# A change to a kernel

A Trainium2 kernel in raw Bass. Each change is traced through the code before it is run; then its result is given, and at the end why.

## The inputs

From the reference program:

~~~python
kernel_name = 'mk_seq_postln_d1_jaxref_r8_f9eae1'
_drawn_inputs = setup_inputs
def setup_inputs(seed: int=0):
    np.random.seed(seed)
    _w = jnp.asarray
    def _L0_attn_setup():
        import jax, jax.numpy as jnp
        import numpy as np
        import math
        B, S, HID = (2, 500, 128)
        H, W, STRIDE = (16, 64, 32)
        D = HID // H
        key = jax.random.key(seed)
        ks = jax.random.split(key, 10)
        std = 0.02
        inp = {'hidden_states': jax.random.normal(ks[0], (B, S, HID), dtype=jnp.float32), 'Wq': jax.random.normal(ks[1], (HID, HID), dtype=jnp.float32) * std, 'bq': jnp.zeros((HID,), dtype=jnp.float32), 'Wk': jax.random.normal(ks[2], (HID, HID), dtype=jnp.float32) * std, 'bk': jnp.zeros((HID,), dtype=jnp.float32), 'Wv': jax.random.normal(ks[3], (HID, HID), dtype=jnp.float32) * std, 'bv': jnp.zeros((HID,), dtype=jnp.float32), 'Wo': jax.random.normal(ks[4], (HID, HID), dtype=jnp.float32) * std, 'bo': jnp.zeros((HID,), dtype=jnp.float32), 'pos_bias': jax.random.normal(ks[5], (H, W, W), dtype=jnp.float32) * std}
        return inp
    _L0_attn_in = _L0_attn_setup()
    def _L0_ffn_setup():
        import jax, jax.numpy as jnp
        import numpy as np
        TOP_K = 2
        key = jax.random.key(seed)
        k0, k1, k2, k3, k4 = jax.random.split(key, 5)
        B, S, D, H, E = (4, 256, 128, 256, 8)
        x = jax.random.normal(k0, (B, S, D), dtype=jnp.float32)
        router_w = jax.random.normal(k1, (E, D), dtype=jnp.float32) * D ** (-0.5)
        w_gate = jax.random.normal(k2, (E, D, H), dtype=jnp.float32) * D ** (-0.5)
        w_up = jax.random.normal(k3, (E, D, H), dtype=jnp.float32) * D ** (-0.5)
        w_down = jax.random.normal(k4, (E, H, D), dtype=jnp.float32) * H ** (-0.5)
        return {'x': x, 'router_w': router_w, 'w_gate': w_gate, 'w_up': w_up, 'w_down': w_down}
    _L0_ffn_in = _L0_ffn_setup()
    _d = {'L0_attn_hidden_states': _L0_attn_in['hidden_states'], 'L0_attn_Wq': _L0_attn_in['Wq'], 'L0_attn_bq': _L0_attn_in['bq'], 'L0_attn_Wk': _L0_attn_in['Wk'], 'L0_attn_bk': _L0_attn_in['bk'], 'L0_attn_Wv': _L0_attn_in['Wv'], 'L0_attn_bv': _L0_attn_in['bv'], 'L0_attn_Wo': _L0_attn_in['Wo'], 'L0_attn_bo': _L0_attn_in['bo'], 'L0_attn_pos_bias': _L0_attn_in['pos_bias'], 'L0_ffn_router_w': _L0_ffn_in['router_w'], 'L0_ffn_w_gate': _L0_ffn_in['w_gate'], 'L0_ffn_w_up': _L0_ffn_in['w_up'], 'L0_ffn_w_down': _L0_ffn_in['w_down']}
    _x0 = _d['L0_attn_hidden_states']
    _d['L0_attn_hidden_states'] = jax.random.normal(jax.random.fold_in(jax.random.key(seed), 1), (32, 256, 128), dtype=_x0.dtype)
    del _x0
    return _d
def setup_inputs(seed=0):
    import zlib
    import numpy as np
    out = dict(_drawn_inputs(seed))
    spreads = {'L0_attn_bq': (0.0, 0.8),
     'L0_attn_bk': (0.0, 2.0),
     'L0_attn_bv': (0.0, 0.1),
     'L0_attn_bo': (0.0, 0.1)}
    factors = {'L0_attn_Wq': 7.716, 'L0_attn_Wk': 7.525, 'L0_attn_pos_bias': 26.638}
    for name, (base, spread) in spreads.items():
        noise = np.random.default_rng([zlib.crc32(name.encode()), seed]).standard_normal(out[name].shape)
        drawn = base * np.exp(spread * noise) if base else spread * noise
        out[name] = jnp.asarray(drawn.astype(out[name].dtype))
    for name, factor in factors.items():
        out[name] = (out[name] * factor).astype(out[name].dtype)
    return out
~~~

## The kernel

This version passes the check below. Parts that the changes do not touch are left out, as marked.

~~~python
from contextlib import ExitStack
import math
import concourse.bass as bass
from concourse import mybir
F32 = mybir.dt.float32
F32R = mybir.dt.float32r
F16 = mybir.dt.float16
BF16 = mybir.dt.bfloat16
U32 = mybir.dt.uint32
I32 = mybir.dt.int32
ALU = mybir.AluOpType
ACT = mybir.ActivationFunctionType
AX_X = mybir.AxisListType.X
P = 128
B, S, DM = 32, 256, 128
H, W, STRIDE = 16, 64, 32
D = DM // H
E, HID = 8, 256
WIDE = DM + E
EPS = 1e-5
EULER = 2.718281828459045
SCALE = 1.0 / float(D) ** 0.5
STEPS = B // 2
TOK = 2 * S
TT = TOK // P
CHUNKS = B * S // TOK
HALF = 256
HT = HALF // P
N_TOK = B * S
TOP = 2
ROW = DM + 2
PARTS = N_TOK // HALF
REGION = N_TOK + HALF
FULL = TOP * N_TOK // HALF
SPARE = E - 1
SLOT_CHUNKS = FULL + SPARE
KNOWN = STEPS - 4
FIRST = ((KNOWN + 1) * TOP * TOK - E * (HALF - 1) + HALF - 1) // HALF
REST = SLOT_CHUNKS - FIRST
AHEAD = CHUNKS
XBUF = 8
HBUF = 4
RBUF = 8
WBUF = 3
LATE = 2
G = 4
C = 4
BY_POOL = (4, 7, 10, 13)
UNITS = [(0, 64), (128, 192), (256, 320), (384, 448), (32, 96), (160, 416), (288, 352)]
NU = len(UNITS)
SHARES = [(1.0, 0.5), (0.5, 0.5), (0.5, 1.0 / 3.0), (2.0 / 3.0, 1.0)]
TURNS = NU + 2
def share(first_token):
    w = (first_token % S) // STRIDE
    return 0 if w == 0 else 3 if w == 6 else 2 if w == 5 else 1
def place(j, g):
    return 8 * (j // 2) + 2 * g + j % 2
def build(nc, x, wq, bq, wk, bk, wv, bv, wo, bo, bias, bias_t, rw_t, wg, wu, wd, out):
    scratch = nc.dram_tensor("scratch", (2, 2, 4, C, D * G, TOK), F16, kind="Internal").ap()
    slots = nc.dram_tensor("slots", (E * REGION + SPARE * HALF, ROW), F32, kind="Internal").ap()
    results = nc.dram_tensor("results", (TOP * N_TOK + (E + SPARE) * HALF, DM), F32, kind="Internal").ap()
    results_steps = results[0:TOP * N_TOK, :].rearrange("(i p t c) d -> i p (t c d)", t=TT, p=P, c=TOP)
    x_steps = x.rearrange("b s d -> (b s) d").rearrange("(i t p) d -> i p t d", t=TT, p=P)
    out_steps = out.rearrange("b s d -> (b s) d").rearrange("(i p t) d -> i p (t d)", t=TT, p=P)
    with ExitStack() as ctx:
        def sb(name, shape, dt=F32):
            return ctx.enter_context(nc.sbuf_tensor(name, shape, dt))
        def sem(name):
            return ctx.enter_context(nc.semaphore(name))
        both = ctx.enter_context(nc.psum_tensor("both", [P, 2, 512], F32))
        bank = [both[:, i, :] for i in range(2)]
        quarter_ps = both[:, :, :].rearrange("p b (h c) -> p (b h) c", h=2)
        score_ps = ctx.enter_context(nc.psum_tensor("score_ps", [P, 2, 512], F32))
        scoret_ps = ctx.enter_context(nc.psum_tensor("scoret_ps", [P, 2, 512], F32))
        o_ps = ctx.enter_context(nc.psum_tensor("o_ps", [P, 512], F32))
        ctx_ps = ctx.enter_context(nc.psum_tensor("ctx_ps", [P, 512], F32))
        ident = sb("ident", [P, P])
        fold_f = sb("fold_f", [P, P])
        fold = sb("fold", [P, P], F16)
        half = sb("half", [P, P], BF16)
        diag = sb("diag", [P, 2, 4, 64])
        minus_half = sb("minus_half", [P, TT])
        w_q, w_k = (sb(n, [P, P]) for n in ("w_q", "w_k"))
        w_v, w_o = (sb(n, [P, WIDE]) for n in ("w_v", "w_o"))
        b_oc = sb("b_oc", [P, 1])
        r_sums = sb("r_sums", [P, 2, E])
        b_q, b_k, b_v, b_qs = (sb(n, [P, 1]) for n in ("b_q", "b_k", "b_v", "b_qs"))
        b_o = sb("b_o", [P, P])
        bias_hl = sb("bias_hl", [P, 2, 1024], F16)
        wgu_sb = sb("wgu_sb", [P, E, 2, 2 * HID])
        wd_sb = sb("wd_sb", [P, E, 2, P])
        lane = sb("lane", [P, E])
        counts = sb("counts", [P, 2, E])
        rows_sb = sb("rows_sb", [P, 2, TOP, TT, ROW])
        slot_at = sb("slot_at", [P, 2, TOP * TT], U32)
        fill_at = sb("fill_at", [P, E], I32)
        result_at = [sb(f"result_at{n}", [P, HT], U32) for n in range(RBUF)]
        expert_at, first_at = sb("expert_at", [P, SLOT_CHUNKS], I32), sb("first_at", [P, SLOT_CHUNKS], I32)
        attention = ExitStack()
        def sb(name, shape, dt=F32):
            return attention.enter_context(nc.sbuf_tensor(name, shape, dt))
        x_sb = sb("x_sb", [P, 2, TT, P])
        xb_sb = sb("xb_sb", [P, 2, TT, P])
        xt_sb = sb("xt_sb", [P, 2, TOK])
        qk_f = sb("qk_f", [P, 2, TOK])
        qk_hl = sb("qk_hl", [P, 2, 2, TOK], F16)
        v_sb = sb("v_sb", [P, 2, NU, H, 2, D + 1])
        neg_max = sb("neg_max", [P, 2, 2, NU, H // 2])
        maxt_sb = sb("maxt_sb", [NU * H, P], BF16)
        max_rows = sb("max_rows", [P, NU * H // 2, 64], BF16)
        prob = sb("prob", [P, 2, 1024])
        recip = sb("recip", [P, 8, 2])
        o_sb = sb("o_sb", [P, 2, 2, 8, D])
        ctxt_sb = sb("ctxt_sb", [P, TOK])
        res = sb("res", [P, TT, P])
        stats = sb("stats", [P, TT, 6])
        mean_var = sb("mean_var", [P, TT, 2])
        ve = sb("ve", [P, TT])
        rstd = sb("rstd", [P, TT])
        shift1 = sb("shift1", [P, TT])
        tri = sb("tri", [P, P], BF16)
        ones = sb("ones", [P, P], BF16)
        euler = sb("euler", [P, TOP * TT])
        x_logit, sum_logit = sb("x_logit", [P, 2, TT, E]), sb("sum_logit", [P, TT, E])
        mean_logit = sb("mean_logit", [P, TT, E])
        logit, top = sb("logit", [P, TT, E]), sb("top", [P, TT, E])
        top_at = sb("top_at", [P, TT, E], U32)
# ... lines 128 to 142 left out
        blocks = products_in.enter_context(nc.sbuf_tensor("blocks", [P, 2, 2, G, 4, TOK], F16))
        stack = products_in.enter_context(nc.sbuf_tensor("stack", [P, 2, 2, G, TOK], F16))
# ... lines 145 to 154 left out
        fill = sb("fill", [P, E, HT, ROW])
        early, wide, turned = [0], [0], [0]
        qk_free = qk_f[:, :, :].rearrange("p n t -> p (n t)")
        hl_free = qk_hl[:, :, :, :].rearrange("p n h t -> p (n h t)").bitcast(F32)
        xt_free = xt_sb[:, 0, :]
        region, marks, upto, number = (reuse(qk_free, early, *n) for n in ((E,), (E, PARTS), (E, E), (FIRST, E)))
        taken, full, cum, jump, ahead, rem, rise = (reuse(qk_free, early, E) for _ in range(7))
        first_of = reuse(qk_free, early, E + 1)
        over, at_most, summed = (reuse(hl_free, wide, *n) for n in ((E, PARTS), (E, E), (E, E)))
        past = reuse(hl_free, wide, FIRST, E)
        jumps = reuse(xt_free, turned, FIRST, E)
        first_f, expert_k = (reuse(xt_free, turned, FIRST) for _ in range(2))
        expert_f, expert_of, used, unused, spare_at, spare_of, at_f = (reuse(hl_free, wide, REST) for _ in range(7))
        rows_made = sem("rows_made")
        chain, neg_done, expo_done = sem("chain"), sem("neg_done"), sem("expo_done")
        wo_ps1, wo_turned, sums_made, r_ps, r_ready = sem("wo_ps1"), sem("wo_turned"), sem("sums_made"), sem("r_ps"), sem("r_ready")
        rank_ps, scattered = sem("rank_ps"), [sem(f"scattered{n}") for n in range(2)]
        qk_in, bqk_in, consts_in = sem("qk_in"), sem("bqk_in"), sem("consts_in")
        ident_made, v_cleared = sem("ident_made"), sem("v_cleared")
        bias_in = sem("bias_in")
        made = sem("made")
        first_constants = sem("first_constants")
        constants = sem("constants")
        bqs_ready = sem("bqs_ready")
        dve_made = sem("dve_made")
        x_in = sem("x_in")
        xt_ps = sem("xt_ps")
        xt_ready = sem("xt_ready")
        qk_ps, qk_copied = sem("qk_ps"), sem("qk_copied")
        v_ps, v_copied = sem("v_ps"), sem("v_copied")
        halves = sem("halves")
        xb_ready = sem("xb_ready")
        scratched = sem("scratched")
        w_turned = sem("w_turned")
        s_stacked = sem("s_stacked")
        t_stacked = sem("t_stacked")
        cleared = sem("cleared")
        rows_cleared = sem("rows_cleared")
        s_ready, max_done = sem("s_ready"), sem("max_done")
        maxt_ps, maxt_ready, rows_in = sem("maxt_ps"), sem("maxt_ready"), sem("rows_in")
        st_ready, exp_done, pv_done = sem("st_ready"), sem("exp_done"), sem("pv_done")
        recip_done, norm_done = sem("recip_done"), sem("norm_done")
        ctx_done, ctxt_ready, wo_ps = sem("ctx_done"), sem("ctxt_ready"), sem("wo_ps")
        res_done, stats_done, mv_done = sem("res_done"), sem("stats_done"), sem("mv_done")
        ve_done, rstd_done, x1_done = sem("ve_done"), sem("rstd_done"), sem("x1_done")
        shift1_done = sem("shift1_done")
        w_in, rw_in = sem("w_in"), sem("rw_in")
        w_high, w_low, w_ready = sem("w_high"), sem("w_low"), sem("w_ready")
        load_in, xt2_ps = [sem(f"load_in{n}") for n in range(XBUF)], sem("xt2_ps")
        x_high, x_low = sem("x_high"), sem("x_low")
        tables, table_at, filled, made_tables = sem("tables"), sem("table_at"), sem("filled"), sem("made_tables")
# ... lines 206 to 214 left out
        N_QK, N_CONST = 2, 4
        LINKS = 16
        def after(eng, semaphore, count):
            if not isinstance(count, int) or count > 0:
                eng.wait_ge(semaphore, count)
        def settle(eng):
            eng.nop(nofuse=True)
        def there(k):
            return not isinstance(k, int) or k < STEPS
        def all_steps(eng, step):
            for i in range(STEPS):
                step(i, i % 2, i == 0, i == STEPS - 1)
        def scratch_free(eng, k):
            after(eng, s_stacked, 80 * (k - 1))
            settle(eng)
            after(eng, t_stacked, 80 * (k - 1))
            settle(eng)
        def store_half(eng, k, par, n, copies=range(C)):
            eng.wait_ge(halves, 4 * k + 2 * n + 2)
            eng.nop(nofuse=True)
            for c in copies:
                part = c % 2 if n == 0 else c // 2
                eng.dma_start(scratch[par, n, :, c, :, :].rearrange("j r t -> r j t"),
                              qk_hl[:, n, part, :]).then_inc(scratched, 16)
        def block_in(eng, par, n, j, signal):
            eng.dma_start(blocks[32 * j:32 * j + 32, par, 1 - n, :, j, :],
                          scratch[par, 1 - n, j].rearrange("c (d g) t -> (c d) g t", g=G)).then_inc(signal, 16)
# ... lines 242 to 246 left out
        def scatter(k, n):
            nc.gpsimd.indirect_dma_start(slots, bass.IndirectOffsetOnAxis(ap=slot_at[:, k % 2, n:n + 1], axis=0),
                                         rows_sb[:, k % 2, n // TT, n % TT, :], None).then_inc(scattered[k % 2], 16)
        def ranks_ps(k):
            return bank[1 if there(k + 2) else 0][:, HALF:2 * HALF]
        def residual_ps(k):
            if there(k + 1):
                return [(quarter_ps[:, :, 0:WIDE], 0, TT)]
            return [(bank[0][:, 0:3 * WIDE].rearrange("p (t c) -> p t c", c=WIDE), 0, 3),
                    (o_ps[:, HALF:HALF + WIDE].unsqueeze(1), 3, TT)]
        def table_value(eng, table, s, largest):
            return eng.value_load(table[0:1, s:s + 1], min_val=0, max_val=largest)
        def turned_scores(i, u):
            return scoret_ps if there(i + 1) or u % 2 == 0 else score_ps
        def turned_ps(s):
            return bank[1 if s < 2 * HT * HBUF or s % 2 else 0][:, 0:HALF]
        attention.close()
        def sb(name, shape, dt=F32):
            return ctx.enter_context(nc.sbuf_tensor(name, shape, dt))
        total_sb = sb("total_sb", [P, 4, TT, DM])
        stats2, mv2 = sb("stats2", [P, 2, TT, 6]), sb("mv2", [P, 4, TT, 2])
        ve2, rstd2, shift2 = sb("ve2", [P, TT]), sb("rstd2", [P, 4, TT]), sb("shift2", [P, 4, TT])
        y_sb = sb("y_sb", [P, 4, TT, DM])
        with nc.Block() as block:
            @block.sync
            def _(sp):
                def load(k, par):
                    after(sp, xt_ps, k)
                    settle(sp)
                    after(sp, xb_ready, k - 1)
                    settle(sp)
                    sp.dma_start(x_sb[:, par, :, :], x_steps[k]).then_inc(x_in, 16)
                load(0, 0)
                for n, src in enumerate((wq, wk)):
                    sp.dma_start(qk_f[:, n, 0:P], src).then_inc(qk_in, 16)
                for dst, src in ((b_q, bq), (b_k, bk)):
                    sp.dma_start(dst[:, :], src.rearrange("(j r a) -> r j a", j=4, a=1),
                                 allow_slow_non_contiguous=True).then_inc(bqk_in, 16)
                for dst, src in ((w_v, wv), (w_o, wo)):
                    sp.dma_start(dst[:, 0:DM], src).then_inc(consts_in, 16)
                sp.dma_start(b_v[:, :], bv.rearrange("(p a) -> p a", a=1)).then_inc(consts_in, 16)
                sp.dma_start(b_o[:, :], bo.rearrange("(a d) -> a d", a=1).to_broadcast([P, DM])).then_inc(consts_in, 16)
                sp.dma_start(w_v[:, DM:WIDE], rw_t).then_inc(rw_in, 16)
                sp.dma_start(b_oc[:, :], bo.rearrange("(p a) -> p a", a=1)).then_inc(rw_in, 16)
                for n, src in ((0, bias), (1, bias_t)):
                    for rows in (0, 64):
                        sp.dma_start(prob[rows:rows + 64, n, :], src).then_inc(bias_in, 16)
                def halves_out(k, par):
                    scratch_free(sp, k)
                    store_half(sp, k, par, 0)
                    store_half(sp, k, par, 1, range(2))
                def landed(k):
                    sp.wait_ge(scratched, 16 * 2 * C * (k + 1))
                    settle(sp)
                def stacks(k, par, n, signal, js=range(4)):
                    after(sp, signal, 80 * k)
                    settle(sp)
                    if isinstance(k, int) and k < 2:
                        sp.wait_ge(cleared, k + 1)
                        settle(sp)
                    sp.dma_start(stack[:, par, n, :, :],
                                 scratch[par, n].rearrange("j c (d g) t -> (j c d) g t", g=G)).then_inc(signal, 16)
                    for j in js:
                        block_in(sp, par, n, j, signal)
                def stacks_s(k, par):
                    after(sp, s_ready, NU * (k - 1))
                    settle(sp)
                    stacks(k, par, 0, s_stacked)
                def stacks_t(k, par):
                    after(sp, st_ready, NU * (k - 1))
                    settle(sp)
                    stacks(k, par, 1, t_stacked)
                def weights():
                    sp.dma_start(wgu_sb[:, :, 1, 0:HID], wg.rearrange("e d h -> d e h")).then_inc(w_in, 16)
                    sp.dma_start(wgu_sb[:, :, 1, HID:2 * HID], wu.rearrange("e d h -> d e h")).then_inc(w_in, 16)
                    sp.dma_start(wd_sb[:, :, :, :], wd.rearrange("e (n p) d -> p e n d", p=P)).then_inc(w_in, 16)
                def rows(k):
                    after(sp, st_ready, NU * k)
                    settle(sp)
                    sp.wait_ge(maxt_ready, k + 1)
                    settle(sp)
                    for a in range(2):
                        sp.dma_start(max_rows[a:a + 65:64, :, :], maxt_sb[:, 64 * a:64 * a + 64]).then_inc(rows_in, 16)
                def step(i, par, first, last):
                    if there(i + 1):
                        stacks_t(i + 1, 1 - par)
                    if there(i + 2):
                        halves_out(i + 2, par)
                    if there(i + 2):
                        landed(i + 2)
                        stacks_s(i + 2, par)
                    if there(i + 3):
                        load(i + 3, 1 - par)
                    if there(i + 1):
                        rows(i + 1)
                load(1, 1)
                store_half(sp, 0, 0, 0)
                landed(0)
                stacks(0, 0, 0, s_stacked, range(2))
                stacks_t(0, 0)
                load(2, 0)
                store_half(sp, 1, 1, 0)
                landed(1)
                stacks_s(1, 1)
                sp.wait_ge(rows_cleared, 1)
                rows(0)
                weights()
                all_steps(sp, step)
                def spare_fills():
                    sp.wait_ge(fill_made, 2)
                    settle(sp)
                    for n in range(SPARE):
                        at = E * REGION + n * HALF
                        sp.dma_start(slots[at:at + HALF, :].rearrange("(p t) c -> p t c", p=P),
                                     fill[:, n, :, :]).then_inc(filled, 16)
                def expert_fills():
                    sp.wait_ge(fill_made, 3)
                    sp.wait_ge(tables_begun, 1)
                    settle(sp)
                    for e in range(E):
                        at = sp.value_load(fill_at[0:1, e:e + 1], min_val=REGION * e, max_val=REGION * e + N_TOK)
                        sp.dma_start(slots[bass.ds(at, HALF), :].rearrange("(p t) c -> p t c", p=P),
                                     fill[:, e, :, :]).then_inc(filled, 16)
                def slots_in(s):
                    after(sp, scaled, s + 1 - XBUF)
                    settle(sp)
# ... lines 373 to 396 left out
                    sp.wait_ge(y_out[n], 16 * CHUNKS // 4)
            @block.gpsimd
            def _(pool):
                count = [0]
                def link(ins):
                    count[0] += 1
                    ins.then_inc(made, 1)
                    pool.wait_ge(made, count[0])
                link(pool.memset(ident[:, :], 0.0))
                link(pool.affine_select(out=ident[:, :], in_=ident[:, :], compare_op=ALU.not_equal, fill=1.0, base=0,
                                        pattern=[[-1, P]], channel_multiplier=1))
                pool.memset(minus_half[:, :], -0.5).then_inc(ident_made, 1)
                link(pool.memset(fold_f[:, :], 0.0))
                for base in (0, 64, -64):
                    link(pool.affine_select(out=fold_f[:, :], in_=fold_f[:, :], compare_op=ALU.not_equal, fill=1.0,
                                            base=base, pattern=[[-1, P]], channel_multiplier=1))
                link(pool.tensor_copy(fold[:, :], fold_f[:, :]))
                windows = half[:, :].rearrange("p (a q) -> p a q", a=2)
                link(pool.memset(half[:, :], 0.0))
                link(pool.affine_select(out=windows, in_=windows, compare_op=ALU.not_equal, fill=1.0, base=0,
                                        pattern=[[-1, 2], [0, 64]], channel_multiplier=1))
                pool.affine_select(out=windows, in_=windows, compare_op=ALU.not_equal, fill=1.0, base=-64,
                                   pattern=[[-1, 2], [0, 64]], channel_multiplier=1).then_inc(first_constants, 1)
                pool.wait_ge(first_constants, 1)
                def add_bias(k, par):
                    pool.wait_ge(x_in, 16 * (k + 1))
                    after(pool, res_done, k - 1)
                    settle(pool)
                    pool.tensor_tensor(xb_sb[:, par, :, :], x_sb[:, par, :, :],
                                       b_o[:, :].unsqueeze(1).to_broadcast([P, TT, P]), ALU.add).then_inc(xb_ready, 1)
                def split(k, ns=range(2)):
                    after(pool, scratched, 16 * 2 * C * k)
                    for n in ns:
                        pool.wait_ge(qk_copied, 2 * k + n + 1)
                        settle(pool)
                        pool.tensor_copy(qk_hl[:, n, 0, :], qk_f[:, n, :]).then_inc(halves, 1)
                        pool.wait_ge(halves, 4 * k + 2 * n + 1)
                        pool.tensor_tensor(qk_hl[:, n, 1, :], qk_f[:, n, :], qk_hl[:, n, 0, :], ALU.subtract).then_inc(halves, 1)
                def deviation(k):
                    pool.wait_ge(mv_done, k + 1)
                    settle(pool)
                    pool.tensor_scalar(ve[:, :], mean_var[:, :, 1], EPS, None, ALU.add).then_inc(ve_done, 1)
                    pool.wait_ge(ve_done, k + 1)
                    after(pool, x1_done, k)
                    settle(pool)
                    pool.tensor_tensor(rstd[:, :], ve[:, :], minus_half[:, :], ALU.pow).then_inc(rstd_done, 1)
                def powers(k):
                    pool.wait_ge(neg_done, k + 1)
                    settle(pool)
                    pool.tensor_tensor(expo[:, :], euler[:, :], neg_top[:, :], ALU.pow).then_inc(expo_done, 1)
                def table_constants():
                    pool.wait_ge(halves, 4 * STEPS)
                    settle(pool)
                    pool.iota(region, pattern=[[REGION, E]], base=0, channel_multiplier=0,
# ... lines 451 to 470 left out
                def behind(i, u):
                    pool.wait_ge(pv_done, NU * i + u + 1)
                    settle(pool)
                def step(i, par, first, last):
                    if last:
                        make_fill()
                    if i >= 3:
                        pool.wait_ge(st_ready, NU * i + 1)
                        settle(pool)
                        scatter(i - 3, NU)
                    if last:
                        deviation(i - 1)
                    if there(i + 2):
                        split(i + 2)
                    if i >= 2:
                        routed(i - 2)
                        behind(i, 1)
                        scatter(i - 2, 0)
                    if there(i + 1):
                        add_bias(i + 1, 1 - par)
                    if not (first or last):
                        deviation(i - 1)
                    if i >= 2:
                        scatter(i - 2, 1)
                        if last:
                            behind(i, 2)
                            scatter(i - 2, 2)
                            scatter(i - 2, 3)
                        else:
                            for u in range(2, 4):
                                behind(i, u)
                                scatter(i - 2, u)
                    if not first:
                        powers(i - 1)
                    if i == STEPS - 3:
                        table_constants()
                    if last:
                        for n in range(TT, TOP * TT):
                            scatter(i - 2, n)
                        routed(i - 1)
                        for n in range(TOP * TT):
                            scatter(i - 1, n)
                    elif i >= 2:
                        for u in range(4, NU):
                            behind(i, u)
                            scatter(i - 2, u)
# ... lines 517 to 546 left out
                for s in range(SLOT_CHUNKS):
# ... lines 548 to 550 left out
                    if s == 4:
                        powers(STEPS - 1)
                    if 14 <= s < 14 + 2 * TOP * TT and s % 2 == 0:
                        if s == 14:
                            routed(STEPS - 1)
# ... lines 556 to 572 left out
            def _(act):
# ... lines 574 to 577 left out
                def xt_copy(k, par):
                    act.wait_ge(xt_ps, k + 1)
                    after(act, v_ps, k - 1)
                    act.copy(xt_sb[:, par, :], bank[1][:, :]).then_inc(xt_ready, 1)
                def qk_copy(k):
                    for n, (b, s) in enumerate(((b_qs, SCALE), (b_k, 1.0))):
                        act.wait_ge(qk_ps, 2 * k + n + 1)
                        after(act, halves, 4 * k - 2 + 2 * n)
                        act.activation(qk_f[:, n, :], bank[n][:, :], ACT.Identity, bias=b[:, :], scale=s).then_inc(qk_copied, 1)
                def values_of(par, units, quarter, a, src, tiles, rows=32):
                    dst = slice(32 * quarter, 32 * quarter + rows)
                    return act.copy(v_sb[dst, par, units, :, a, 0:D],
                                    quarter_ps[32 * src:32 * src + rows, tiles, 0:P].rearrange("p t (h d) -> p t h d", d=D))
                def v_copy(k, par, part):
                    if part == 0:
                        act.wait_ge(v_ps, k + 1)
                        after(act, pv_done, NU * (k - 1))
                        act.copy(x_logit[:, k % 2, :, :], quarter_ps[:, :, DM:WIDE])
                        for a in range(2):
                            values_of(par, slice(0, TT), 2 * a, a, 2 * a, slice(0, TT), 64)
                    elif part == 1:
                        for quarter in range(2):
                            values_of(par, slice(TT, NU), quarter, 0, quarter + 1, slice(0, 3))
                    else:
                        values_of(par, slice(4, 7, 2), 2, 1, 3, slice(0, 3, 2))
                        values_of(par, slice(4, 7, 2), 3, 1, 0, slice(1, 4, 2))
                        values_of(par, slice(5, 6), 2, 1, 1, slice(3, 4))
                        values_of(par, slice(5, 6), 3, 1, 2, slice(3, 4)).then_inc(v_copied, 1)
                def router_sums():
                    act.wait_ge(r_ps, 1)
                    act.copy(w_o[:, DM:WIDE], o_ps[:, 0:E])
                    act.copy(r_sums[:, :, :].rearrange("p a e -> p (a e)"), o_ps[:, E:3 * E]).then_inc(r_ready, 1)
                def norm(k, ts):
                    if ts[0] == 0:
                        act.wait_ge(shift1_done, k + 1)
                        after(act, scattered[k % 2], 16 * TOP * TT * (k // 2))
                        settle(act)
                    for t in ts:
                        last = act.activation(rows_sb[:, k % 2, 0, t, 0:DM], res[:, t, :], ACT.Identity,
                                              bias=shift1[:, t:t + 1], scale=rstd[:, t:t + 1])
                    if ts[-1] == TT - 1:
                        last.then_inc(x1_done, 1)
                def ctx_copy(k):
                    act.wait_ge(ctx_done, NU * (k + 1))
                    after(act, wo_ps, k)
                    act.activation(ctxt_sb[:, :], ctx_ps[:, :], ACT.Identity, bias=b_v[:, :], scale=1.0).then_inc(ctxt_ready, 1)
                def step(i, par, first, last):
                    if not first:
                        ctx_copy(i - 1)
                    for u in range(NU):
                        act.wait_ge(st_ready, NU * i + u + 1)
                        after(act, pv_done, NU * i + u - 1)
                        act.activation(prob[:, (par + u) % 2, :], turned_scores(i, u)[:, :, :].rearrange("p b c -> p (b c)"),
                                       ACT.Exp).then_inc(exp_done, 1)
                        if u == 0 and first:
                            xt_copy(2, 0)
                        if u == (1 if first else 0) and there(i + 2):
                            qk_copy(i + 2)
                        if 2 <= u < 5 and there(i + 1):
                            v_copy(i + 1, 1 - par, u - 2)
                        if u == 3 and there(i + 2):
                            scratch_free(act, i + 2)
                            store_half(act, i + 2, par, 1, range(2, C))
                        if u in ((2, 3) if last else (5, 6)) and not first:
                            norm(i - 1, (0, 1) if u in (2, 5) else (2, 3))
                        if u == 5 and 4 <= i < 4 + E:
                            weights_high(i - 4)
                        if u == 5 and last:
                            act.wait_ge(w_low, E)
                            act.wait_ge(tables, 1)
                            weights_in(0, expert_of(0))
                    if there(i + 3):
                        xt_copy(i + 3, 1 - par)
                def weights_high(e):
                    if e == 0:
                        act.wait_ge(w_in, 48)
                    act.copy(wgu_sb[:, e, 0, :].bitcast(F32R), wgu_sb[:, e, 1, :]).then_inc(w_high, 1)
                def expert_of(s):
                    return table_value(act, expert_at, s, E - 1)
                def weights_in(s, e):
                    after(act, up_ps, s + 1 - WBUF)
                    settle(act)
                    act.copy(w_slot[:, s % WBUF, :, :], wgu_sb[:, e, :, :]).then_inc(w_ready, 1)
                def high(s):
                    act.wait_ge(xt2_ps, s + 1)
                    after(act, up_ps, s + 1 - HBUF)
                    settle(act)
                    act.copy(x_hi[:, s % HBUF, :], turned_ps(s)).then_inc(x_high, 1)
                def silu(s):
                    act.wait_ge(gate_ps, s + 1)
                    after(act, h_done, s - 1)
                    act.activation(silu_sb[:, s % 2, :], (score_ps, scoret_ps)[s % 2][:, 0, :], ACT.Silu).then_inc(silu_done, 1)
# ... lines 670 to 673 left out
                qk_copy(0)
                store_half(act, 0, 0, 1)
                xt_copy(1, 1)
                act.wait_ge(cleared, 1)
# ... lines 678 to 684 left out
                for part in range(3):
                    v_copy(0, 0, part)
                store_half(act, 1, 1, 1)
                act.wait_ge(wo_ps1, 1)
                act.copy(ctxt_sb[:, 0:P], o_ps[:, HALF:HALF + P]).then_inc(wo_turned, 1)
# ... lines 690 to 720 left out
            def _(dve):
                def clear(par):
                    dve.memset(blocks[:, par, :, :, :, :].rearrange("p n g j t -> p (n g j t)").bitcast(F32),
                               0.0).then_inc(cleared, 1)
# ... lines 725 to 743 left out
                def maximum(k, par, v, ps=score_ps):
                    dve.wait_ge(s_ready, NU * k + v + 1)
                    dve.tensor_reduce(neg_max[:, par, :, v, :], ps[:, :, :].rearrange("p b (h k) -> p b h k", k=W),
                                      AX_X, ALU.max, negate=True).then_inc(max_done, 1)
                def max_copy(k):
                    dve.wait_ge(maxt_ps, k + 1)
                    after(dve, rows_in, 32 * k)
                    dve.tensor_copy(maxt_sb[:, :], bank[0][0:NU * H, 0:P]).then_inc(maxt_ready, 1)
                def normalise(i, par, u):
                    n = NU * i + u
# ... lines 754 to 760 left out
                def residual(k, par):
                    dve.wait_ge(wo_ps, k + 1)
                    dve.wait_ge(xb_ready, k + 1)
                    after(dve, x1_done, k)
                    for ps, t0, t1 in residual_ps(k):
                        dve.tensor_tensor(sum_logit[:, t0:t1, :], ps[:, :, DM:WIDE], x_logit[:, par, t0:t1, :], ALU.add)
                        last = dve.tensor_tensor(res[:, t0:t1, :], ps[:, :, 0:DM], xb_sb[:, par, t0:t1, :], ALU.add)
                    last.then_inc(res_done, 1)
                def deviations(k):
# ... lines 770 to 784 left out
                def second_rows(k):
                    dve.wait_ge(x1_done, k + 1)
                    settle(dve)
                    dve.tensor_copy(rows_sb[:, k % 2, 1, :, 0:DM], rows_sb[:, k % 2, 0, :, 0:DM]).then_inc(rows_made, 1)
                def link(ins, k, n):
                    ins.then_inc(chain, 1)
                    dve.wait_ge(chain, LINKS * k + n)
                    settle(dve)
# ... lines 793 to 848 left out
                def step(i, par, first, last):
                    for u in range(TURNS):
                        if there(i + 1):
                            v = u if first else u + 1
                            if v < NU:
                                maximum(i + 1, 1 - par, v)
                            if u == (NU if first else NU - 1):
                                max_copy(i + 1)
                        if u == NU and there(i + 2):
                            maximum(i + 2, par, 0)
                        if u == 0 and last:
                            residual(i - 1, 1 - par)
                            deviations(i - 1)
                        if 1 <= u <= NU:
                            normalise(i, par, u - 1)
                        if u == 6 and 4 <= i < 4 + E:
                            weights_low(i - 4)
                        if u == 6 and i == STEPS - 2:
                            count_known(par)
                        if not (first or last):
                            if u == 1:
                                residual(i - 1, 1 - par)
                            if u == 2:
                                deviations(i - 1)
                            if u == 3:
                                top_a(i - 1)
                            if u == 4:
                                shift_x1(i - 1)
                                top_b(i - 1)
                            if u == 5:
                                gates(i - 1)
                            if u == 6:
                                places(i - 1, 1 - par)
                            if u == 8:
                                second_rows(i - 1)
                        if last:
                            if u == 1:
                                shift_x1(i - 1)
                                place_known_a()
                            if u == 2:
                                place_known_b()
                            if u == 3:
                                top_a(i - 1)
                                top_b(i - 1)
                            if u == 4:
                                gates(i - 1)
                            if u == 5:
                                places(i - 1, 1 - par)
                                second_rows(i - 1)
# ... lines 898 to 903 left out
                def tied(ins):
                    done[0] += 1
                    ins.then_inc(made_tables, 1)
                    dve.wait_ge(made_tables, done[0])
# ... lines 908 to 919 left out
                def place_known_a():
                    tied(dve.tensor_tensor(past, number, cum.unsqueeze(1).to_broadcast([P, FIRST, E]), ALU.is_ge))
                    tied(dve.tensor_reduce(expert_k, past, AX_X, ALU.add))
# ... lines 923 to 948 left out
                def sum_left():
                    tied(dve.tensor_scalar(jump, rise, -float(HALF), float(REGION), ALU.mult, ALU.add))
                    tied(dve.tensor_tensor(summed, at_most, rem.unsqueeze(1).to_broadcast([P, E, E]), ALU.mult))
                    tied(dve.tensor_reduce(cum, summed, AX_X, ALU.add))
                def place_rest_a():
                    tied(dve.tensor_tensor(past[:, 0:REST, :], number[:, 0:REST, :],
                                           cum.unsqueeze(1).to_broadcast([P, REST, E]), ALU.is_ge))
                    tied(dve.tensor_reduce(expert_f, past[:, 0:REST, :], AX_X, ALU.add))
                def place_rest_b():
                    tied(dve.tensor_tensor(jumps[:, 0:REST, :], past[:, 0:REST, :],
                                           jump.unsqueeze(1).to_broadcast([P, REST, E]), ALU.mult))
                    tied(dve.tensor_reduce(first_f[:, 0:REST], jumps[:, 0:REST, :], AX_X, ALU.add))
                def place_rest_c():
                    tied(dve.tensor_scalar(at_f, number[:, 0:REST, 0], first_of[:, 0:1], float(HALF), ALU.add, ALU.mult))
                    tied(dve.tensor_tensor(at_f, at_f, first_f[:, 0:REST], ALU.add))
                    tied(dve.tensor_scalar(used, expert_f, float(E), None, ALU.is_lt))
# ... lines 965 to 1054 left out
                def summed_by(k):
                    return len([n for n in range(k + 1) if (n in BY_POOL) == (k in BY_POOL)])
                choices(0)
                for k in range(CHUNKS):
# ... lines 1059 to 1061 left out
                        last = dve.bn_stats(stats2[:, k % 2, t, :], total_sb[:, k % 4, t, :])
                    last.then_inc(stats2_done, 1)
                    if 0 < k < CHUNKS - 1 and k + 1 not in BY_POOL:
                        choices(k + 1)
                    dve.wait_ge(stats2_done, k + 1)
                    after(dve, shift2_done, k - 3)
                    for t in range(TT):
                        last = dve.bn_aggr(mv2[:, k % 4, t, :], stats2[:, k % 2, t, :])
                    last.then_inc(mv2_done, 1)
                    if k == 0:
                        choices(1)
                    if k:
                        shift(k - 1)
                k = CHUNKS - 1
                shift(k)
                after(dve, y_out[k % 4], 16 * (k // 4))
                settle(dve)
                for t in range(2, TT):
                    last = dve.tensor_scalar(y_sb[:, k % 4, t, :], total_sb[:, k % 4, t, :], mv2[:, k % 4, t, 0:1],
                                             rstd2[:, k % 4, t:t + 1], ALU.subtract, ALU.mult)
                last.then_inc(last_rows, 1)
            @block.tensor
            def _(pe):
                pe.wait_ge(ident_made, 1)
                def turn_x(k, par):
                    pe.wait_ge(x_in, 16 * (k + 1))
                    if k == 1:
                        pe.wait_ge(qk_copied, 2)
                    elif k >= 2:
                        pe.wait_ge(v_copied, k - 1)
                        after(pe, chain, LINKS * (k - 4) + 13)
                    for t in range(TT):
                        last = pe.transpose(bank[1][:, t * P:(t + 1) * P], x_sb[:, par, t, :], ident[:, :])
                    last.then_inc(xt_ps, 1)
                def project_qk(k, par):
                    after(pe, maxt_ready, k - 1)
                    pe.wait_ge(xt_ready, k + 1)
                    if k == 1:
                        pe.wait_ge(qk_copied, 2)
                    for n, w in enumerate((w_q, w_k)):
                        if k == 0:
                            pe.wait_ge(w_turned, n + 1)
                        pe.matmul(bank[n][:, :], w[:, :], xt_sb[:, par, :], start=True, stop=True).then_inc(qk_ps, 1)
                def router_products():
                    pe.wait_ge(rw_in, 32)
                    pe.wait_ge(wo_turned, 1)
                    pe.wait_ge(sums_made, 2)
                    for n, part in enumerate((0, 2, 1)):
                        last = pe.matmul(o_ps[:, n * E:(n + 1) * E], ctxt_sb[:, part * P:(part + 1) * P], w_v[:, DM:WIDE],
                                         start=True, stop=True)
                    last.then_inc(r_ps, 1)
                def ranks(k):
                    pe.wait_ge(chain, LINKS * k + 7)
                    pe.wait_ge(res_done, k + 1)
                    if there(k + 2):
                        pe.wait_ge(v_copied, k + 3)
                    width = (TT + 1) * E
                    m = member[:, :, :].rearrange("p t e -> p (t e)")
# ... lines 1120 to 1151 left out
                def bias_t(i, u):
                    after(pe, exp_done, NU * i + u - (0 if there(i + 1) or u == 0 else 1))
                    for n in range(2):
                        pe.matmul(turned_scores(i, u)[:, n, :], fold[:, :], bias_hl[:, 1, n * 512:n * 512 + 512],
                                  start=True, stop=False, skip_group_check=True)
# ... lines 1157 to 1192 left out
                def context(i, par, u):
# ... lines 1194 to 1197 left out
                    for a in range(2):
                        t0 = UNITS[u][a]
                        for e in range(2):
                            rows = slice(64 * e, 64 * e + 64)
                            last = pe.matmul(ctx_ps[rows, t0:t0 + W],
                                             o_sb[:, (par + u) % 2, a, :, :].rearrange("p h d -> p (h d)"),
                                             diag[:, e, share(t0), :], start=(u == 0 and a == 0), stop=(u == NU - 1),
                                             skip_group_check=True)
                    last.then_inc(ctx_done, 1)
                def project_out(k):
                    pe.wait_ge(ctxt_ready, k + 1)
                    if there(k + 1):
                        pe.wait_ge(maxt_ready, k + 2)
                    after(pe, chain, LINKS * (k - 1) + 13)
                    if there(k + 3):
                        pe.wait_ge(qk_copied, 2 * (k + 4))
                    if k == 0:
# ... lines 1215 to 1219 left out
                def turn_maxima(k, par):
                    pe.wait_ge(max_done, NU * (k + 1))
                    pe.wait_ge(v_copied, k + 1)
                    pe.transpose(bank[0][0:NU * H, 0:P], neg_max[:, par, :, :, :].rearrange("p n u h -> p (n u h)"),
                                 ident[:, :]).then_inc(maxt_ps, 1)
                def step(i, par, first, last):
                    for u in range(TURNS):
                        if u < NU:
                            if u or first:
                                bias_t(i, u)
                            v = u if first else u + 1
                            if there(i + 1) and v < NU:
                                bias_s(i + 1, v)
                            scores_t(i, par, u)
                            if there(i + 1) and v < NU:
                                scores(i + 1, 1 - par, v)
                        if u == (NU if first else NU - 1) and there(i + 1):
                            turn_maxima(i + 1, 1 - par)
                        if u == 0:
                            if first:
                                turn_x(2, 0)
                            elif last:
                                project_out(i - 1)
                            elif there(i + 2):
                                project_qk(i + 2, par)
                        if u == NU and there(i + 2):
                            bias_s(i + 2, 0)
                        if u == NU and there(i + 2):
                            scores(i + 2, par, 0)
                        if u == NU + 1:
                            if there(i + 1):
                                bias_t(i + 1, 0)
                        if u == NU and there(i + 3):
                            turn_x(i + 3, 1 - par)
                        if u == NU and last:
                            turn(0)
                        if first and u == 2:
                            pe.wait_ge(constants, 1)
                        if u >= 2:
                            context(i, par, u - 2)
                        if last and u == 5:
                            ranks(i - 1)
                        if 1 <= u <= NU:
                            values(i, par, u - 1)
                        if u == 1 and first:
                            project_qk(2, 0)
                        if u == 1 and not (first or last):
                            project_out(i - 1)
                        if u == 2 and there(i + 1):
                            project_v(i + 1, 1 - par)
                        if u == 5 and not (first or last):
                            ranks(i - 1)
                def turn(s):
# ... lines 1273 to 1281 left out
                    for q in range(HT):
                        last = pe.transpose(turned_ps(s)[:, q * P:(q + 1) * P], xin[:, s % XBUF, q, 0:DM], ident[:, :])
                    last.then_inc(xt2_ps, 1)
                def gate_up(s):
# ... lines 1286 to 1315 left out
                project_v(0, 0)
                pe.transpose(o_ps[:, HALF:HALF + P], w_o[:, 0:DM], ident[:, :]).then_inc(wo_ps1, 1)
                pe.wait_ge(dve_made, 2)
                for v in range(NU):
# ... lines 1320 to 1341 left out
def kernel(**inputs):
# ... lines 1343 to 1363 left out
    for name, v in arrays.items():
        v = np.ascontiguousarray(v)
        feeds[f"in_{name}"] = v
        args.append(nc.dram_tensor(f"in_{name}", v.shape, mb.dt.from_np(v.dtype), kind="ExternalInput").ap())
    args.append(nc.dram_tensor("out_0", (B, S, DM), mb.dt.float32, kind="ExternalOutput").ap())
# ... lines 1369 to 1372 left out
~~~

## The check

Each version is built for the chip and then run in the instruction-level simulator with its race detector on. The run must end, and the outputs must be finite and agree with the reference within bounds. A version can fail by a data race, a semaphore race, a deadlock, NaN or inf, wrong values, a read of memory that it has not written, or a refusal by the build. The simulator fills memory that was never written with NaN and refuses most reads of bytes that still belong to an earlier tile. The race detector takes semaphore waits and drains, with what follows from them, as order. Queue order serves between TensorE's matmuls and transposes, except in the row-tile case below; on another engine it does not order a compute instruction's write after an earlier compute instruction's read, whatever the distance. It also counts as data races, when nothing orders them, two engines on one PSUM bank and 32-partition quadrant, reads included; two matmuls from different row tiles of one tiling mode into one bank and quadrant; and two Pool instructions in which different Q7 cores both read or both write the same 16 partitions, the cores being counted from each operand's start partition. A wait on an engine's compute instruction covers its earlier compute instructions. Most reads of SBUF or PSUM bytes last written under another tensor's name are refused, padding included.

## Change 1, to the kernel above

~~~diff
--- before.py
+++ after.py
@@ -39,6 +39,7 @@
 REST = SLOT_CHUNKS - FIRST
 AHEAD = CHUNKS
 XBUF = 8
+XDEEP = 3
 HBUF = 4
 RBUF = 8
 WBUF = 3
@@ -99,7 +100,7 @@
         attention = ExitStack()
         def sb(name, shape, dt=F32):
             return attention.enter_context(nc.sbuf_tensor(name, shape, dt))
-        x_sb = sb("x_sb", [P, 2, TT, P])
+        x_sb = sb("x_sb", [P, XDEEP, TT, P])
         xb_sb = sb("xb_sb", [P, 2, TT, P])
         xt_sb = sb("xt_sb", [P, 2, TOK])
         qk_f = sb("qk_f", [P, 2, TOK])
@@ -270,13 +271,13 @@
         with nc.Block() as block:
             @block.sync
             def _(sp):
-                def load(k, par):
-                    after(sp, xt_ps, k)
+                def load(k):
+                    after(sp, xt_ps, k + 1 - XDEEP)
                     settle(sp)
-                    after(sp, xb_ready, k - 1)
+                    after(sp, xb_ready, k + 1 - XDEEP)
                     settle(sp)
-                    sp.dma_start(x_sb[:, par, :, :], x_steps[k]).then_inc(x_in, 16)
-                load(0, 0)
+                    sp.dma_start(x_sb[:, k % XDEEP, :, :], x_steps[k]).then_inc(x_in, 16)
+                load(0)
                 for n, src in enumerate((wq, wk)):
                     sp.dma_start(qk_f[:, n, 0:P], src).then_inc(qk_in, 16)
                 for dst, src in ((b_q, bq), (b_k, bk)):
@@ -294,7 +295,7 @@
                 def halves_out(k, par):
                     scratch_free(sp, k)
                     store_half(sp, k, par, 0)
-                    store_half(sp, k, par, 1, range(2))
+                    store_half(sp, k, par, 1)
                 def landed(k):
                     sp.wait_ge(scratched, 16 * 2 * C * (k + 1))
                     settle(sp)
@@ -328,6 +329,8 @@
                     for a in range(2):
                         sp.dma_start(max_rows[a:a + 65:64, :, :], maxt_sb[:, 64 * a:64 * a + 64]).then_inc(rows_in, 16)
                 def step(i, par, first, last):
+                    if there(i + 3):
+                        load(i + 3)
                     if there(i + 1):
                         stacks_t(i + 1, 1 - par)
                     if there(i + 2):
@@ -335,16 +338,14 @@
                     if there(i + 2):
                         landed(i + 2)
                         stacks_s(i + 2, par)
-                    if there(i + 3):
-                        load(i + 3, 1 - par)
                     if there(i + 1):
                         rows(i + 1)
-                load(1, 1)
+                load(1)
                 store_half(sp, 0, 0, 0)
                 landed(0)
                 stacks(0, 0, 0, s_stacked, range(2))
                 stacks_t(0, 0)
-                load(2, 0)
+                load(2)
                 store_half(sp, 1, 1, 0)
                 landed(1)
                 stacks_s(1, 1)
@@ -422,7 +423,7 @@
                     pool.wait_ge(x_in, 16 * (k + 1))
                     after(pool, res_done, k - 1)
                     settle(pool)
-                    pool.tensor_tensor(xb_sb[:, par, :, :], x_sb[:, par, :, :],
+                    pool.tensor_tensor(xb_sb[:, par, :, :], x_sb[:, k % XDEEP, :, :],
                                        b_o[:, :].unsqueeze(1).to_broadcast([P, TT, P]), ALU.add).then_inc(xb_ready, 1)
                 def split(k, ns=range(2)):
                     after(pool, scratched, 16 * 2 * C * k)
@@ -635,9 +636,6 @@
                             qk_copy(i + 2)
                         if 2 <= u < 5 and there(i + 1):
                             v_copy(i + 1, 1 - par, u - 2)
-                        if u == 3 and there(i + 2):
-                            scratch_free(act, i + 2)
-                            store_half(act, i + 2, par, 1, range(2, C))
                         if u in ((2, 3) if last else (5, 6)) and not first:
                             norm(i - 1, (0, 1) if u in (2, 5) else (2, 3))
                         if u == 5 and 4 <= i < 4 + E:
@@ -1091,7 +1089,7 @@
                         pe.wait_ge(v_copied, k - 1)
                         after(pe, chain, LINKS * (k - 4) + 13)
                     for t in range(TT):
-                        last = pe.transpose(bank[1][:, t * P:(t + 1) * P], x_sb[:, par, t, :], ident[:, :])
+                        last = pe.transpose(bank[1][:, t * P:(t + 1) * P], x_sb[:, k % XDEEP, t, :], ident[:, :])
                     last.then_inc(xt_ps, 1)
                 def project_qk(k, par):
                     after(pe, maxt_ready, k - 1)
~~~

### Trace

1. The diff, in order.
   - `XDEEP = 3` is added.
   - `x_sb` grows from 2 to 3 slots: 4·128·4 = 2048 bytes more per partition.
   - `load(k)` waits `xt_ps` and `xb_ready` at k − 2 (before: k and k − 1), writes slot k % 3 and increments `x_in`.
   - `halves_out` stores all four copies of half 1 into `scratch` on SP.
   - SP `step` issues `load(i + 3)` first instead of after `stacks_s`.
   - The prologue calls lose `par`.
   - `add_bias` and `turn_x` read `x_sb[:, k % XDEEP]`.
   - ACT loses `scratch_free` and `store_half(..., range(2, C))` at u == 3.

2. Space. The printed persistent tensors come to about 60.5 KB. The attention tensors printed ahead of `blocks` come to about 62 KB with the new slot, and `blocks` plus `stack` to 65536 + 16384 = 81920 bytes. That is about 204 KB against roughly 208 KiB = 212992 bytes. Lines 128-142 and 145-154 also allocate and are left out, so the total cannot be formed. The printed part does not overflow, and growth is 2 KiB.

3. Slot indices. Load k writes slot k % 3, and both readers take k % 3.
   - k = 0, 1, 2 go to slots 0, 1, 2; k = 3 goes to slot 0; k = 8 to slot 2; k = 15 to slot 0.
   - Reuse of a slot by load k must follow `turn_x(k-3)` and `add_bias(k-3)`.
   - `xt_ps >= k - 2` means transposes 0..k−3 are done, and `xb_ready >= k - 2` covers additions 0..k−3. For k = 3 both are 1; for k = 15 both are 13.
   - The write-after-read side closes on those two waits.

4. The moved stores. Is the count into `scratched` still 16·2·C = 128 per step?
   - Before, SP gave 4 + 2 and ACT gave 2 transfers. Now SP gives 4 + 4 = 8, so 128.
   - `landed(k)` waits 128·(k+1), and `split(k)` waits 128·k before rewriting `qk_hl`.
   - For n = 1, copies c = 2, 3 use part c // 2 = 1, and `halves >= 4k + 4` covers that part.
   - `scratch_free(sp, k)` stands ahead of both calls, so the protection that ACT's removed `scratch_free` gave is kept.
   - Prologue steps 0 and 1 still split the work between SP (n = 0) and ACT (n = 1). This closes.

5. Does the earlier `load(i + 3)` block SP in a cycle?
   - At i = 0 it waits `xt_ps >= 1` and `xb_ready >= 1`. The calls for step 0 of `add_bias` and `turn_x` are in left-out prologue lines, but the earlier code's `load(2, 0)` already needed `xb_ready >= 1` in SP's prologue.
   - At middle i = 6 it waits `xb_ready >= 7`, given by Pool's `add_bias(6)` in Pool step 5. That sits after `split(7)`, `routed(3)` and `behind(5, 1)`.
   - These need PE step 5, which uses `stacks_t(5)` from SP step 4, and `rows(5)`, also from SP step 4. `stacks_s(7)` and `stacks_t(6)` of SP step 5 are issued before SP step 6 as well.
   - At the last load, i = 12, k = 15, the waits are 13 and 13, met by Pool step 11 in the same way.
   - No printed line closes a cycle.

6. Completion counting on `x_in`. Every load adds 16 to the same semaphore, and readers wait `x_in >= 16 * (k + 1)`. Can increments of a later load be present while load k is still in flight?
   - Before: `load(1, 1)` waited `xt_ps >= 1`. That follows `turn_x(0)`, which itself waited `x_in >= 16`. So load 0 had landed before load 1 was issued. The same held for each k: `xt_ps >= k` implies `x_in >= 16k`, leaving one load in flight.
   - After, k = 1: `after(sp, xt_ps, -1)` and `after(sp, xb_ready, -1)` emit no wait, since `after` skips counts not above 0.
   - Between `load(0)` and `load(1)`, SP's program holds only DMA issues for `qk_f`, biases, `w_v`, `w_o`, `b_o`, `b_oc` and `prob`, plus function definitions. None waits. The `nop` in `settle` only spaces the sequencer.
   - Loads 0 and 1 are therefore both issued with nothing ordering the completion of load 0 before the increments of load 1.
   - `turn_x(0)` waits `x_in >= 16`, which increments of load 0, of load 1, or a mixture can meet.

7. Could the shared SP queue close that? The Trainium skill's page "DMA: Bandwidth & Descriptors" says completion is not FIFO per issuing engine. It also warns that two DMAs in flight on one semaphore let the count pass with the first not fully landed, and asks for one semaphore per in-flight slot. Queue order gives no help here.

8. Later trips.
   - k = 2: both counts are 0, so again there is no direct wait. `landed(0)` before it depends on projected step-0 data, hence on `turn_x(0)` passing 16, but nothing there waits for 32. By `load`'s own waits alone, loads 1 and 2 can overlap.
   - k = 8: the wait is `xt_ps >= 6`, which only shows that `turn_x(5)` saw `x_in >= 96`. Loads 6 and 7 are not proved landed by `load`'s own waits. The other waits in SP's step, such as `landed(7)` in step 5, bring in some of that order because they rest on `turn_x(7)`. So the steady state may be ordered through them.
   - The prologue case has no such rescue: `load(1)` precedes every wait of SP that stands on x data.

9. Weighing. Slot reuse, the `scratched` totals and the SP ordering hold on the printed lines. The fault met first is at the start: `load(0)` and `load(1)` are unordered on `x_in`, while PE and Pool wait for the intermediate value 16. This is a property of the program on every schedule. It shows as a wait that different increments can meet. The consequence on a chip, PE reading `x_sb` slot 0 before it is filled, comes only on some schedules and ranks below. A space refusal remains a small possibility because allocations are left out. The forecast is a semaphore race on `x_in`.

Verdict before the run: it fails with a semaphore race (chance of passing: 6 in 100).

### Result

The version failed with a semaphore race.

~~~text
SemaphoreRace: SP (I-71) increments semaphore 123:x_in from 16 to 32 and is not ordered after PE (I-10266)'s wait for it >= 16, which can be met by SP (I-54) (incremented it to 16) and also by this update: on hardware the wait may pass after either.
~~~

## Trying a fix

Step 6 found it: I-54 is `load(0)`, I-71 `load(1)`, and PE's I-10266 is `turn_x(0)` waiting for 16. Each of the three slots gets its own `x_in` semaphore; restoring old waits would give up the third slot's early load.

~~~diff
--- before.py
+++ after.py
@@ -179,5 +179,5 @@
         bqs_ready = sem("bqs_ready")
         dve_made = sem("dve_made")
-        x_in = sem("x_in")
+        x_in = [sem(f"x_in{n}") for n in range(XDEEP)]
         xt_ps = sem("xt_ps")
         xt_ready = sem("xt_ready")
@@ -277,5 +277,5 @@
                     after(sp, xb_ready, k + 1 - XDEEP)
                     settle(sp)
-                    sp.dma_start(x_sb[:, k % XDEEP, :, :], x_steps[k]).then_inc(x_in, 16)
+                    sp.dma_start(x_sb[:, k % XDEEP, :, :], x_steps[k]).then_inc(x_in[k % XDEEP], 16)
                 load(0)
                 for n, src in enumerate((wq, wk)):
@@ -421,5 +421,5 @@
                 pool.wait_ge(first_constants, 1)
                 def add_bias(k, par):
-                    pool.wait_ge(x_in, 16 * (k + 1))
+                    pool.wait_ge(x_in[k % XDEEP], 16 * (k // XDEEP + 1))
                     after(pool, res_done, k - 1)
                     settle(pool)
@@ -1083,5 +1083,5 @@
                 pe.wait_ge(ident_made, 1)
                 def turn_x(k, par):
-                    pe.wait_ge(x_in, 16 * (k + 1))
+                    pe.wait_ge(x_in[k % XDEEP], 16 * (k // XDEEP + 1))
                     if k == 1:
                         pe.wait_ge(qk_copied, 2)
~~~

Load k raises its slot's semaphore to 16 * (k // 3 + 1). The previous load there, k − 3, was waited for by `turn_x(k-3)` and `add_bias(k-3)`, and both finish before `xt_ps` and `xb_ready` reach k − 2. Two more semaphores are needed. The remaining risks are a left-out use of `x_in`, the 2 KiB growth, and the shifted overlap of attention tensors with later ones; together they weigh moderately. Chance of passing: 77 in 100.

The patched version passed the check.

The run confirms the cure in the simulator; the version was not run on a chip. The patch adds no wait and gives up no part of the change: the three slots, the early `load(i + 3)` and the stores moved to SP all remain. That left-out lines use `x_in` nowhere else was a guess, which the pass bears out. The four edits were tested only together. Naming `turn_x(0)` for PE's wait rests on a left-out prologue call.

## Why change 1 failed

The rule comes from the message and from the Trainium skill's page "DMA: Bandwidth & Descriptors": two DMAs in flight on one semaphore can fill the count before the first has landed. Before the change, `after(sp, xt_ps, k)` put `load(1, 1)` behind `turn_x(0)` and its full count. On a chip, by that page, the transpose may read stale parts of slot 0 (not run).

The trace in hindsight. The forecast before the first run was right. Step 6 decided it, and step 7 ruled out the shared queue as protection.

Step 8 is false in "such as `landed(7)` in step 5, bring in some of that order". `load(8)` now opens SP step 5, so `landed(7)` comes after it. The last such wait before it is `landed(6)` in step 4, which rests on `turn_x(6)` and its wait for 112. For load 8 the suggestion that the steady state "may be ordered through them" has no support in `landed(7)`.

Step 2 was left open by left-out allocations, and step 5 rested partly on left-out prologue calls. The patched version passed with the same three slots and moved stores, which settles for this check the doubts about space, deadlock and `scratched`.

To carry over. When a buffer of DMA loads is deepened and the waits before each load are relaxed, check whether two loads can now be in flight on one semaphore while a wait stands for the count of the earlier one alone, starting with the first trips, where `k + 1 - XDEEP` is not above 0 and no wait is emitted.
